# A change to a kernel

A Trainium2 kernel in raw Bass. Each change is traced through the code before it is run; then its result is given, and at the end why.

## The inputs

From the reference program:

~~~python
kernel_name = 'mk_prb_d2_jaxref_r8_25bf72'
~~~

The reference program's inputs, by name, type and shape:

~~~text
L0_attn_x: float32 [4, 256, 512]
L0_attn_Win: float32 [64, 512]
L0_attn_bin: float32 [64]
L0_attn_ln1_w: float32 [4, 64]
L0_attn_ln1_b: float32 [4, 64]
L0_attn_phz_re: float32 [4, 64]
L0_attn_phz_im: float32 [4, 64]
L0_attn_lc_re: float32 [4, 64]
L0_attn_lc_im: float32 [4, 64]
L0_attn_sc_lin: float32 [4, 64]
L0_attn_ln2_w: float32 [4, 64]
L0_attn_ln2_b: float32 [4, 64]
L0_attn_W1: float32 [4, 256, 64]
L0_attn_b1: float32 [4, 256]
L0_attn_W2: float32 [4, 64, 256]
L0_attn_b2: float32 [4, 64]
L0_attn_lnl_w: float32 [64]
L0_attn_lnl_b: float32 [64]
L0_attn_Wout: float32 [512, 64]
L0_attn_bout: float32 [512]
L0_ffn_gate_t: int32 [1792, 512]
L0_ffn_up_t: int32 [1792, 512]
L0_ffn_down_t: int32 [512, 1792]
L0_ffn_gate_s: float32 [1792]
L0_ffn_up_s: float32 [1792]
L0_ffn_down_s: float32 [512]
L1_attn_mask: int32 [512, 512]
L1_attn_weight: float32 [512, 512]
L1_attn_bias: float32 [512]
L1_ffn_U1: float32 [512, 128]
L1_ffn_V1: float32 [128, 2752]
L1_ffn_U2: float32 [1376, 128]
L1_ffn_V2: float32 [128, 512]
L1_ffn_b1: float32 [2752]
L1_ffn_b2: float32 [512]
~~~

## The kernel

This version passes the check below. Parts that the changes do not touch are left out, as marked.

~~~python
from contextlib import ExitStack
import concourse.bass as bass
from concourse import mybir
# ... lines 4 to 9 stand in the diff
AX = mybir.AxisListType
P = 128
NTOK, D = 1024, 512
NBLK = 2
BT = NTOK // NBLK
TPB = BT // P
KT = D // P
SEQ = 256
SPB = BT // SEQ
DEPTH, DIM, DFF = 4, 64, 256
FH = DFF // P
FF = 1792
FT = FF // P
# ... lines 23 to 28 stand in the diff
UNITS = 3
FIRST = 2
RING = 6
DPIECES = 4
# ... lines 33 to 37 left out
def columns(parts):
    at, n = {}, 0
    for name, width in parts:
        at[name] = n
        n += width
    return at, n
EARLY_AT, N_EARLY = columns(EARLY)
LATE_AT, N_LATE = columns(LATE)
# ... lines 46 to 49 left out
def dense_order():
# ... lines 51 to 60 left out
    hidden = [("hidden", 1, i) for i in range(IT)]
    dense += hidden[:2] + [("attn", 1, 0)] + hidden[2:]
    dense += [("attn", 1, 1), ("hidden_end", 1), ("attn", 1, 2), ("zcopy", 1), ("attn", 1, 3)]
    dense += [("out", 1, t) for t in range(TPB)]
    return dense
# ... lines 66 to 74 stand in the diff
def build_order():
    dense = dense_order()
    after = [[] for _ in dense]
    def place(slots, jobs):
        assert len(slots) == len(jobs)
        for at, job in zip(slots, jobs):
            after[int(at)].append((at, job))
    place(LOAD_AT, [[("load", i)] for i in range(2, len(CODE_LOADS))])
    place(GROW_AT, [[("grow", i)] for i in range(EARLY_GROWTHS, GROWTHS)] + [[("seed", 3)], [("turn",)]])
# ... lines 84 to 92 stand in the diff
    place(U1_CAST_AT, [[("cast", "U1", 0)]])
    place(V1_AT, [[("cast", "V1", i)] for i in range(len(V1_CHUNKS))])
# ... lines 95 to 102 left out
    order = []
# ... lines 104 to 109 left out
    for step, rest in zip(dense, after):
        order.append(step)
        for _, job in sorted(rest, key=lambda r: r[0]):
            order += job
    return order
# ... lines 115 to 123 stand in the diff
ROOTN = 16
GROWTHS = SEQ.bit_length() - 1
LAG = 3
CODE_LOADS = (("gate", 2, 6), ("up", 2, 6), ("gate", 6, 14), ("up", 6, 14), ("down", 0, 7), ("down", 7, 14))
U1_AT = 85
LOAD_AT = (1.8, 1.9, 15.7, 12.9)
GROW_AT = (0, 0, 0, 0, 0.6, 0.8)
# ... lines 131 to 137 stand in the diff
XBIAS_AT = (22.6, 29.3)
MASK_AT = (33.1, 37.8, 39.5, 41.3, 42.4)
# ... lines 140 to 165 stand in the diff
            continue
        if kind == "xt" and step[1] == 0 and step[2] >= 2:
            take(step, RING + step[2] - 2)
# ... lines 169 to 178 stand in the diff
        elif kind == "hidden":
            take(("hgate", *step[1:]))
# ... lines 181 to 186 left out
def two_layers(nc: bass.Bass, x, gate, up, down, mask, weight, v1, u2, u1, v2, params, params2, wide64,
               rows, rows64, out):
    order = build_order()
# ... lines 190 to 195 left out
    with ExitStack() as ctx:
        def sb(name, shape, dt=F32, at=ctx):
            return at.enter_context(nc.sbuf_tensor(name, shape, dt))
        def sem(name):
            return ctx.enter_context(nc.semaphore(name))
        def overlay(first, second):
            size = lambda group: sum(w * (2 if dt == F16 else 4) for _, w, dt in group)
            small, large = sorted((first, second), key=size)
            with ExitStack() as s:
                tiles = {n: s.enter_context(nc.sbuf_tensor(n, [P, w], dt)) for n, w, dt in small}
            tiles |= {n: ctx.enter_context(nc.sbuf_tensor(n, [P, w], dt)) for n, w, dt in large}
            return tiles
        X = sb("X", [P, NTOK // P, D])
        XN = sb("XN", [P, TPB, D])
        stage = sb("stage", [P, NSTAGE, D], I32)
# ... lines 211 to 224 stand in the diff
                     [("yh1", KT * BT, F32R), ("yl1", KT * BT, F32R),
                      ("acth", UNITS * BT, F32R), ("actl", UNITS * BT, F32R)])
        r3 = overlay([("downw", FT * D, F16)],
                     [("V2h", D, F32R), ("V2l", D, F32R), ("zh", BT, F32R), ("zl", BT, F32R),
                      ("bias", 2 * D, F32)])
# ... lines 230 to 237 stand in the diff
                     [("Wh", KT * D, F32R), ("Wl", KT * D, F32R)])
        U1h, U1l = sb("U1h", [P, KT * RANK], F32R), sb("U1l", [P, KT * RANK], F32R)
        silu = sb("silu", [P, UNITS, BT])
        hid = sb("hid", [P, UNITS, BT])
        tmp = sb("tmp", [P, D])
# ... lines 243 to 246 left out
        sq = [sb(f"sq{b}", [P, TPB, DIM + 1]) for b in range(NBLK)]
        wsum = sb("wsum", [P, DEPTH * FH])
# ... lines 249 to 253 left out
        rad = sb("rad", [P, DEPTH])
        warm = sb("warm", [P, 1])
# ... lines 256 to 262 stand in the diff
        yl = [tile(r0, "yl0", KT), tile(r2, "yl1", KT)]
        codes = {"gate": tile(r1, "gatew", FT), "up": tile(r1, "upw", FT), "down": tile(r3, "downw", FT)}
# ... lines 265 to 274 stand in the diff
        turned = r4["turned"][:].rearrange("p (e l t) -> p e l t", e=2, l=DEPTH)
        prod = r4["prod"][:].rearrange("p (l a t c) -> p l a t c", l=DEPTH, a=2, c=2)
# ... lines 277 to 282 left out
        def col(name, i=0, n=1):
            tile, at = (early, EARLY_AT[name]) if name in EARLY_AT else (late, LATE_AT[name])
            return tile[:, at + i:at + i + n]
        ident, twocentre = col("ident", 0, P), col("twocentre", 0, DIM)
        winT = col("win", 0, KT * DIM).rearrange("p (k d) -> p k d", k=KT)
        w2T = col("w2", 0, DEPTH * FH * DIM).rearrange("p (l h d) -> p l h d", l=DEPTH, h=FH)
# ... lines 289 to 295 stand in the diff
        stage_in = [sem(f"stage_in{i}") for i in range(NSTAGE)]
        full = [sem(f"psum_full{i}") for i in range(RING + 2)]
        dve_chain, pool_chain = sem("dve_chain"), sem("pool_chain")
        xn_ready = sem("xn_ready")
        xt_hi, xt_lo = sem("xt_hi"), sem("xt_lo")
# ... lines 301 to 311 left out
        h_full = [sem(f"h_full{b}") for b in range(NBLK)]
        ln_ready = [sem(f"ln_ready{b}") for b in range(NBLK)]
        y_ready = [sem(f"y_ready{b}") for b in range(NBLK)]
        z_ready = [sem(f"z_ready{b}") for b in range(NBLK)]
        ff_ready = [sem(f"ff_ready{b}") for b in range(NBLK)]
# ... lines 317 to 323 stand in the diff
        wo_added = [sem(f"wo_added{b}") for b in range(NBLK)]
        act_used = sem("act_used")
# ... lines 326 to 332 stand in the diff
        def wait_full(eng, key):
            bank, turn = psum_at[key]
            eng.wait_ge(full[bank], turn)
        def released(key):
# ... lines 337 to 347 stand in the diff
                "up": lambda: (hid_ready, unit(b, rest[0]) + 1),
                "down": lambda: (down_read, at),
# ... lines 350 to 357 left out
        def wait_bank(pe, key):
            bank, turn = psum_at[key]
            if turn > 1:
                pe.wait_ge(*released(tenant[bank, turn - 1]))
        def bank_of(key):
            return banks[psum_at[key][0]]
# ... lines 364 to 386 left out
        ln_count = 2 * DEPTH + 1
# ... lines 388 to 397 left out
        def _(sp):
# ... lines 399 to 436 left out
            sp.dma_start(bias, rows[2:4].partition_broadcast(P)).then_inc(bias_in, 16)
            for t in range(NTOK // P):
                sp.wait_ge(out_ready, t + 1)
                c = slice(0, D // 2) if t == NTOK // P - 1 else slice(0, D)
                sp.dma_start(out[t][:, c], X[:, t, c]).then_inc(out_done, 16)
# ... lines 442 to 444 left out
        def _(pe):
            def transpose_tile(key, ready, count):
                wait_bank(pe, key)
                pe.wait_ge(ready, count)
                for k in range(KT):
                    mm = pe.transpose(bank_of(key)[:, k * P:(k + 1) * P],
                                      XN[:, key[2], k * P:(k + 1) * P], ident)
                mm.then_inc(full_of(key), 1)
# ... lines 453 to 456 left out
            def low_rank_down(b, i):
                n = unit1(b, i)
                pe.wait_ge(hid_lo, n + 1)
                if i == 0:
                    if b == 0:
                        pe.wait_ge(part_lo, general.index(("U2", 0)) + 1)
                        pe.wait_ge(ln_ready[0], ln_count)
                    else:
                        pe.wait_ge(z_lo, 1)
                if b == 0 and i * RANK // D > 0:
                    pe.wait_ge(part_lo, general.index(("U2", i * RANK // D)) + 1)
                K, c = rows_of(i), slice(i * RANK, (i + 1) * RANK)
                mm = three_passes(banks[RING][:], [w[0:K, c] for w in split["U2"]],
# ... lines 470 to 477 stand in the diff
                for k in range(KT):
                    w = codes[kind][:, f, k * P:(k + 1) * P]
                    pe.matmul(bank_of(key)[:, c], w, xh[b][:, k, c], start=(k == 0), stop=False)
# ... lines 481 to 487 stand in the diff
            pe.wait_ge(prm_in, 16)
            for step in order:
                kind = step[0]
                if kind in ("xt", "yt"):
                    if step[0:2] == ("xt", 1):
                        transpose_tile(step, xn_act, step[2] + 1)
                    else:
                        layer = 0 if kind == "xt" else 1
# ... lines 496 to 526 stand in the diff
                    pe.wait_ge(low_ready[b], l + 1)
                    pe.wait_ge(part_lo, general.index(("W1", ((l + 1) * DFF - 1) // D)) + 1)
                    for half in range(FH):
# ... lines 530 to 533 left out
                        pe.matmul(bank_of(key)[:], W1l[:, c], xs[b], start=False,
                                  stop=True).then_inc(full_of(key), 1)
# ... lines 536 to 548 stand in the diff
                    wait_bank(pe, step)
                    pe.wait_ge(low_ready[b], DEPTH + 1)
# ... lines 551 to 555 left out
                elif kind == "first":
# ... lines 557 to 560 left out
                    pe.wait_ge(xt_lo, t + 1)
                    for kind in ("gate", "up"):
                        wait_codes(pe, kind, f)
                        mm = gate_up((kind, 0, f), slice(t * P, (t + 1) * P), f)
                        if t == TPB - 1:
                            mm.then_inc(full_of((kind, 0, f)), 1)
                elif kind in ("gate", "up") and (step[1] > 0 or step[2] >= FIRST):
# ... lines 568 to 570 left out
                    pe.wait_ge(xt_lo, TPB * (b + 1))
# ... lines 572 to 640 left out
        def _(act):
            def hidden_hi(n):
# ... lines 643 to 647 left out
                else:
                    b, i = divmod(n - NBLK * FT, IT)
                    K = rows_of(i)
                    if i >= UNITS:
                        act.wait_ge(act_used, b * (IT - 1) + i - UNITS + 1)
                    act.activation(acth[0:K, n % UNITS, :], hid[0:K, n % UNITS, :],
                                   ACT.Copy).then_inc(hid_hi, 1)
            act.dma_start(X[:, 0, D // 2:D], x[0][:, D // 2:D]).then_inc(x0_in, 16)
# ... lines 656 to 660 left out
            for step in order:
                kind = step[0]
                if kind == "norm" and step[1:3] == (0, 1):
                    t = step[3]
                    act.wait_ge(nmr_ready, 1)
                    wait_full(act, ("xt", 0, t))
                    act.activation(XN[:, t, :], X[:, TPB + t, :], ACT.Identity, bias=nmr[:, 1, t:t + 1],
                                   scale=root[NBLK][:, t:t + 1]).then_inc(xn_act, 1)
                elif kind == "xt":
                    _, b, t = step
                    wait_full(act, step)
# ... lines 672 to 684 stand in the diff
                    act.activation(codes[what][:, i, :], stage[:, slot(step[1:]), :],
                                   ACT.Copy).then_inc(codes_ready["act"], 1)
                elif kind == "decay":
                    act.wait_ge(size_ready, 1)
                    act.activation(rad[:], pz[:, 3, :], ACT.Tanh).then_inc(rad_ready, 1)
                elif kind == "yt":
                    _, b, t = step
                    wait_full(act, step)
                    src = bank_of(step)[:].rearrange("p (k n) -> p k n", k=KT)
                    act.activation(yh[b][:, :, t * P:(t + 1) * P], src, ACT.Copy).then_inc(yt_hi, 1)
                elif kind == "ln":
                    b = step[1]
                    squared[b] += 1
                    act.wait_ge(h_full[b], squared[b])
                    act.activation(sq[b][:, :, 0:DIM], h[b], ACT.Square, scale=DIM ** -0.5).then_inc(sq_ready[b], 1)
# ... lines 700 to 707 stand in the diff
                        (col("lnl_w"), col("lnl_b"))
# ... lines 709 to 723 stand in the diff
                    if n >= UNITS:
                        act.wait_ge(hid_ready, n - UNITS + 1)
                    wait_full(act, step)
                    act.activation(silu[:, n % UNITS, :], bank_of(step)[:], ACT.Silu,
                                   scale=col("gate_s", f)).then_inc(silu_ready, 1)
# ... lines 729 to 732 left out
                elif kind == "u1":
                    wait_full(act, step)
                    act.activation(ph, bank_of(step)[:], ACT.Copy).then_inc(p_hi, 1)
                elif kind == "hidden":
                    _, b, i = step
                    n = unit1(b, i)
                    K = rows_of(i)
                    act.wait_ge(hid_ready, n - UNITS + 1)
                    wait_full(act, ("hgate", b, i))
                    act.activation(silu[0:K, n % UNITS, :], bank_of(("hgate", b, i))[0:K, :], ACT.Silu,
                                   bias=col("fb_gate", i)[0:K, :]).then_inc(silu_ready, 1)
# ... lines 744 to 747 left out
                elif kind == "zcopy":
                    wait_full(act, ("zsum", step[1]))
                    act.activation(zh, banks[RING][:], ACT.Copy).then_inc(z_hi, 1)
            last = NTOK // P - 1
            act.wait_ge(out_ready, last + 1)
            act.dma_start(out[last][:, D // 2:D], X[:, last, D // 2:D]).then_inc(last_done, 16)
        @block.vector
        def _(dve):
            counts = {}
            def emit(ins, signal=dve_chain, hold=True):
                counts[id(signal)] = counts.get(id(signal), 0) + 1
                ins.then_inc(signal, 1)
                if hold:
# ... lines 761 to 772 stand in the diff
                    _, layer, b, t = step
# ... lines 774 to 786 left out
                elif kind == "norm":
# ... lines 788 to 794 left out
                    if before >= 0:
                        wait_full(dve, ("yt" if before >= NBLK else "xt", before % NBLK, t))
                    emit(dve.tensor_scalar(XN[:, t, :], X[:, n, :], mv[:, t, 0:1], root[NBLK][:, t:t + 1],
                                           ALU.subtract, ALU.mult), xn_ready)
                elif kind == "xt":
# ... lines 800 to 802 left out
                    src = bank_of(step)[:].rearrange("p (k n) -> p k n", k=KT)
                    emit(dve.tensor_tensor(xl[b][:, :, c], src, xh[b][:, :, c], ALU.subtract), xt_lo)
                elif kind == "yt":
# ... lines 806 to 808 left out
                    src = bank_of(step)[:].rearrange("p (k n) -> p k n", k=KT)
# ... lines 810 to 815 left out
                elif kind == "rows":
                    n = (DEPTH + 1) * DIM
# ... lines 818 to 833 stand in the diff
                    mini_norms[b] += 1
                    if k == 0:
                        dve.wait_ge(eps_ready, NBLK)
                    dve.wait_ge(sq_ready[b], k + 1)
                    emit(dve.tensor_reduce(var[b][:], sq[b][:], AX.X, ALU.add), var_ready[b])
                elif kind == "scale":
# ... lines 840 to 845 left out
                    else:
                        src = h[b].unsqueeze(2).to_broadcast([P, TPB, 2, DIM])
                        dst = lno[b].rearrange("p t (c d) -> p t c d", c=2)
                        by = root[b][:].unsqueeze(2).unsqueeze(3).to_broadcast([P, TPB, 2, DIM])
# ... lines 850 to 863 stand in the diff
                    elif b == 0:
                        dve.wait_ge(table_ready, l)
# ... lines 866 to 876 stand in the diff
                    c0, c1 = chunk_range(what, i)
                    src = stage[:, slot(step[1:]), 0:c1 - c0]
# ... lines 879 to 885 left out
                    else:
                        src = src.bitcast(F32)
                        if what == "V1":
                            wait_full(dve, ("up", 1, 2 * i + 1))
                        if what == "U2":
                            wait_full(dve, ("up", 1, FT - 1))
                        if what == "V2":
                            wait_full(dve, ("down", 1, TPB - 1))
# ... lines 894 to 911 left out
                elif kind == "down" and step[3] == DPIECES - 1:
                    _, b, t, _ = step
                    n = b * TPB + t
                    wait_full(dve, ("down", b, t))
                    if n == 0:
# ... lines 917 to 925 stand in the diff
                    wait_full(dve, step)
# ... lines 927 to 931 left out
                elif kind == "hidden":
                    _, b, i = step
                    n = unit1(b, i)
                    K = rows_of(i)
# ... lines 936 to 946 left out
                elif kind == "out":
# ... lines 948 to 950 left out
                    wait_full(dve, ("attn", b, t))
                    emit(dve.tensor_tensor(X[:, n, :], X[:, n, :], bank_of(("attn", b, t))[:],
                                           ALU.add), out_ready)
        @block.gpsimd
        def _(pool):
# ... lines 956 to 959 left out
                pool.wait_ge(pool_chain, done[0])
# ... lines 961 to 967 stand in the diff
            rooted = [0] * NBLK + [0]
# ... lines 969 to 973 left out
            for step in order:
                kind = step[0]
                if kind == "seed" and step[1] == 0:
                    re, im = col("re", 0, DEPTH), col("im", 0, DEPTH)
                    s2, whole, inv, size, zero, re1, im1, c1 = (pz[:, i, :] for i in range(8))
# ... lines 979 to 1060 left out
                elif kind == "hidden":
                    n = unit1(step[1], step[2])
                    K = rows_of(step[2])
# ... lines 1064 to 1073 left out
                elif kind == "cast" and step[1:] in general:
# ... lines 1075 to 1078 left out
                    pool.tensor_tensor(lo[:, c0:c1], stage[:, slot(step[1:]), 0:c1 - c0].bitcast(F32),
                                       hi[:, c0:c1].bitcast(F32), ALU.subtract).then_inc(part_lo, 1)
def kernel(**inputs):
# ... lines 1082 to 1085 left out
    A = {k[8:]: v for k, v in a.items() if k.startswith("L0_attn_")}
    tern = {k[7:]: v for k, v in a.items() if k.startswith("L0_ffn_")}
    low = {k[7:]: v for k, v in a.items() if k.startswith("L1_ffn_")}
# ... lines 1089 to 1096 left out
    eye = np.eye(DIM, dtype=np.float32)
# ... lines 1098 to 1104 stand in the diff
        "re": both(A["phz_re"]), "im": both(A["phz_im"]),
# ... lines 1106 to 1146 left out
~~~

## The check

Each version is built for the chip and then run in the instruction-level simulator with its race detector on. The run must end, and the outputs must be finite and agree with the reference within bounds. A version can fail by a data race, a semaphore race, a deadlock, NaN or inf, wrong values, a read of memory that it has not written, or a refusal by the build. The simulator fills memory that was never written with NaN and refuses most reads of bytes that still belong to an earlier tile.

## Change 1, to the kernel above

~~~diff
--- before.py
+++ after.py
@@ -4,6 +4,7 @@
 F32 = mybir.dt.float32
 F32R = mybir.dt.float32r
 F16 = mybir.dt.float16
+BF16 = mybir.dt.bfloat16
 I32 = mybir.dt.int32
 ALU = mybir.AluOpType
 ACT = mybir.ActivationFunctionType
@@ -23,6 +24,9 @@
 INTER, RANK = 1376, 128
 IT = -(-INTER // P)
 MB = 32
+QUAD = 32
+ROWPARTS = 3
+HSCALE = DIM
 EPS = 1e-5
 FIRST_LOADS = 4
 NSTAGE = 5
@@ -66,9 +70,10 @@
 def chain(b):
     jobs = [[("win", b), ("ln", b)], [("scale", b)]]
     for l in range(DEPTH):
-        jobs += [[("t1", b, l)], [("scan", b, l)], [("z", b, l), ("ln", b)], [("scale", b)], [("t3", b, l)],
-                 [("low", b)], [("w1", b, l)], [("w2", b, l), ("ln", b)], [("scale", b)]]
-    return jobs + [[("tf", b)], [("low", b)], [("wo", b, 0), ("wo", b, 1)], [("wo", b, 2), ("wo", b, 3)]]
+        jobs += [[("t1", b, l)], [("scan", b, l)], [("zhigh", b, l)], [("zlow", b, l)], [("z", b, l), ("ln", b)],
+                 [("scale", b)], [("t3", b, l)], [("low", b, l)], [("w1", b, l)], [("wlow", b, l)],
+                 [("w2", b, l), ("ln", b)], [("scale", b)]]
+    return jobs + [[("tf", b)], [("low", b, DEPTH)], [("wo", b, 0), ("wo", b, 1)], [("wo", b, 2), ("wo", b, 3)]]
 def norm_big(layer, b):
     return ([[("stats", layer, b, t)] for t in range(TPB)] + [[("root", layer, b, 0, TPB)]]
             + [[("norm", layer, b, t)] for t in range(TPB)])
@@ -84,9 +89,9 @@
     place(LN_AT, norm_big(0, 1))
     place(TABLE_AT, [[("table", l)] for l in range(DEPTH)])
     place(XT_AT, [[("xt", 1, t)] for t in range(TPB)])
-    place(XCOPY_AT, [[("xcopy", 1, t)] for t in range(TPB)])
+    place(PREP_AT, [[("rowparts",)], [("winparts",)]])
     place(W1_AT, [[("cast", "W1", i)] for i in range(DEPTH * DFF // D)])
-    place(W2_AT, [[("centre", "w2")]])
+    place(W2_AT, [[("centre", "w2"), ("w2parts",)]])
     place(WOUT_AT, [[("cast", "Wout", 0)]])
     place(XBIAS_AT, [[("xbias", b)] for b in range(NBLK)])
     place(MASK_AT, [[("cast", "mask", k)] for k in range(KT)] + [[("maskones",)]])
@@ -115,9 +120,12 @@
 PROLOGUE = ((("stats", 0), ("stats", 1), ("load", 0), ("norm", 0), ("seed", 0), ("stats", 2), ("norm", 1), ("seed", 1)),
             (("xt", 0), ("codes", 0), ("norm", 2), ("seed", 2), ("stats", 3), ("grow", 0)),
             (("xt", 1), ("codes", 1), ("first", 0, 0), ("norm", 3), ("load", 1), ("grow", 1)),
-            (("xt", 2), ("rows", 0), ("first", 0, 1), ("xcopy", 0), ("first", 1, 0), ("grow", 2), ("grow", 3)),
-            (("xt", 3), ("centre", 0), ("first", 1, 1), ("xcopy", 1), ("first", 2, 0), ("first", 2, 1), ("xcopy", 2),
-             ("first", 3, 0), ("first", 3, 1), ("xcopy", 3)))
+            (("xt", 2), ("rows", 0), ("first", 0, 1), ("first", 1, 0), ("grow", 2), ("grow", 3)),
+            (("xt", 3), ("centre", 0), ("first", 1, 1), ("first", 2, 0), ("first", 2, 1), ("first", 3, 0), ("first", 3, 1)))
+WORK = {"gate": 4096, "up": 4096, "first": 2048, "down": 1792, "xt": 1024, "yt": 1024, "t1": 1024, "t3": 1024,
+        "tf": 1024, "win": 4400, "z": 800, "w1": 2048, "w2": 2600, "wo": 1024, "u1": 6144, "hidden": 4608,
+        "hidden_end": 4608, "attn": 6144, "out": 1536}
+DRAIN = 2800
 EARLY_GROWTHS = 4
 WARM = 15
 FILL = 3
@@ -131,7 +139,7 @@
 LN_AT = (0, 0, 0, 0, 0.4, 2.2, 4.7, 6.7, 8.4)
 TABLE_AT = (5.1, 5.4, 6.1, 10.4)
 XT_AT = (4.3, 5.8, 8.0, 9.5)
-XCOPY_AT = (5.3, 7.4, 8.7, 10.0)
+PREP_AT = (0.1, 0.2)
 W1_AT = (5.8, 7.4)
 W2_AT = (8.6,)
 WOUT_AT = (32.2,)
@@ -140,26 +148,35 @@
 U1_CAST_AT = (45.3,)
 V1_AT = (48.1, 52.0, 56.9, 60.1, 65.6, 68.0)
 U2_AT = (73.0, 73.8, 75.3)
-CHAIN_AT = ((1.6, 5.3, 7.5, 7.5, 10.1, 11.4, 13.4, 14.2, 15.2, 17.4, 19.2, 21.4, 21.5, 26.1, 27.3, 28.9, 30.2, 32.6, 34.6, 35.5, 37.2, 37.9, 41.6, 44.4, 45.5, 45.8, 47.7, 50.0, 51.2, 53.7, 55.4, 58.2, 59.1, 61.0, 62.4, 63.7, 66.1, 69.6, 72.0, 73.1, 74.6, 75.5), (12.3, 14.4, 15.7, 16.3, 18.1, 19.6, 23.3, 24.5, 26.1, 27.3, 29.3, 31.3, 32.4, 35.0, 37.3, 38.6, 38.7, 41.5, 42.0, 44.7, 46.0, 46.0, 50.3, 52.9, 53.6, 54.6, 55.1, 58.3, 60.2, 61.3, 64.2, 66.7, 68.6, 69.5, 72.8, 74.4, 75.3, 76.1, 78.2, 78.7, 82.0, 82.5))
+CHAIN_AT = ((1.6, 5.3, 7.5, 7.5, 8.8, 9.3, 10.1, 11.4, 13.4, 14.2, 15.2, 16.5, 17.4, 19.2, 21.4, 21.5, 23.8, 24.7, 26.1, 27.3, 28.9, 30.2, 32.6, 33.8, 34.6, 35.5, 37.2, 37.9, 39.8, 40.5, 41.6, 44.4, 45.5, 45.8, 47.7, 49.1, 50.0, 51.2, 53.7, 55.4, 56.8, 57.4, 58.2, 59.1, 61.0, 62.4, 63.7, 65.1, 66.1, 69.6, 72.0, 73.1, 74.6, 75.5), (12.3, 14.4, 15.7, 16.3, 17.2, 17.6, 18.1, 19.6, 23.3, 24.5, 26.1, 26.8, 27.3, 29.3, 31.3, 32.4, 33.7, 34.2, 35.0, 37.3, 38.6, 38.7, 41.5, 41.8, 42.0, 44.7, 46.0, 46.0, 48.1, 49.0, 50.3, 52.9, 53.6, 54.6, 55.1, 57.0, 58.3, 60.2, 61.3, 64.2, 65.5, 66.0, 66.7, 68.6, 69.5, 72.8, 74.4, 74.9, 75.3, 76.1, 78.2, 78.7, 82.0, 82.5))
 WMASK_AT = (67.6, 69.3, 75.7, 75.9)
 W_AT = (82.3, 83.1, 85.4, 87.1)
 LN1_AT = ((76.0, 76.1, 76.1, 76.9, 76.9, 78.0, 78.4, 78.4, 78.4, 80.2, 81.0, 81.3, 82.1), (82.0, 86.3, 87.4, 90.0, 90.1, 91.6, 92.9, 93.4, 94.6, 95.5, 96.4, 97.7, 98.8))
 YBIAS_AT = ((99.7, 103.0, 104.8, 108.7), (111.4, 116.1, 128.2, 128.7))
 V2_AT = (88.4,)
 def place_psum(order):
-    where, turns, n = {}, [0] * (RING + 2), 0
-    open_bank = None
+    begins, clock = {}, 0
+    for step in order:
+        begins[step] = clock
+        clock += WORK.get(step[0], 0)
+    def free_at(key):
+        kind, b, *rest = (*key, 0)[:4] if len(key) > 1 else (*key, 0)
+        last = {"t1": ("zlow", b, *rest[:1]), "t3": ("low", b, *rest[:1]), "tf": ("low", b, DEPTH),
+                "w1": ("wlow", b, *rest[:1]), "attn": ("out", b, *rest[:1]),
+                "down": ("down", b, *rest[:1], DPIECES - 1), "hgate": ("hidden", b, *rest[:1]),
+                "hup": ("hidden", b, *rest[:1])}.get(kind, key)
+        return begins.get(last, 0) + WORK.get(last[0], 0) + DRAIN
+    where, turns, free = {}, [0] * (RING + 2), [0] * RING
     def take(key, bank=None):
-        nonlocal n
         if bank is None:
-            n += n % RING == open_bank
-            bank = n % RING
-            n += 1
+            bank = min(range(RING), key=lambda i: (free[i], i))
+            free[bank] = free_at(key)
         turns[bank] += 1
         where[key] = (bank, turns[bank])
     for f in range(FIRST):
         for kind in ("gate", "up"):
             take((kind, 0, f))
+            free[where[kind, 0, f][0]] = begins["first", TPB - 1, f] + DRAIN
     for step in order:
         kind = step[0]
         if kind in ("gate", "up") and step[1] == 0 and step[2] < FIRST:
@@ -169,10 +186,8 @@
         elif kind in ("xt", "yt", "t1", "t3", "tf", "wo", "maskones", "gate", "up", "u1"):
             take(step)
         elif kind == "down":
-            key = ("down", *step[1:3])
             if step[3] == 0:
-                take(key)
-            open_bank = where[key][0] if step[3] < DPIECES - 1 else None
+                take(("down", *step[1:3]))
         elif kind == "w1":
             for half in range(FH):
                 take((*step, half))
@@ -211,14 +226,15 @@
         early, late = sb("early", [P, N_EARLY]), sb("late", [P, N_LATE])
         W1h, W1l = sb("W1h", [P, DEPTH * DFF], F32R), sb("W1l", [P, DEPTH * DFF], F32R)
         Wouth, Woutl = sb("Wouth", [P, D], F32R), sb("Woutl", [P, D], F32R)
-        onesr = sb("onesr", [P, P], F32R)
+        ones = sb("ones", [P, P], BF16)
         bc = sb("bc", [P, 2, D])
-        rowhl = sb("rowhl", [P, DEPTH + 1, DIM], F32R)
-        r0 = overlay([("XT", KT * BT, F32), ("xh0", KT * BT, F16), ("xl0", KT * BT, F16)],
+        rowp = sb("rowp", [P, DEPTH + 1, DIM], BF16)
+        centre16 = sb("centre16", [P, DIM], F16)
+        r0 = overlay([("xh0", KT * BT, F16), ("xl0", KT * BT, F16), ("winp", 2 * KT * DIM, F16),
+                      ("w2p", 2 * DEPTH * FH * DIM, F16)],
                      [("yh0", KT * BT, F32R), ("yl0", KT * BT, F32R)])
         r5 = overlay([("xh1", KT * BT, F16), ("xl1", KT * BT, F16)], [("U2h", IT * RANK, F32R)])
-        r6 = overlay([(f"uscan{b}", BT, F32) for b in range(NBLK)],
-                     [(f"xs{b}", BT, F32R) for b in range(NBLK)])
+        xs = [sb(f"xs{b}", [P, BT], F32R)[:] for b in range(NBLK)]
         r1 = overlay([("gatew", FT * D, F16), ("upw", FT * D, F16)],
                      [("V1h", FT * D // 2, F32R), ("V1l", FT * D // 2, F32R)])
         r2 = overlay([("hidh", FT * BT, F16), ("hidl", FT * BT, F16)],
@@ -230,8 +246,8 @@
         U2l = sb("U2l", [P, IT * RANK], F32R)
         mini = []
         for b in range(NBLK):
-            mini += [(f"lno{b}", TPB * P, F32), (f"ymini{b}", BT, F32),
-                     (f"yff{b}", FH * BT, F32)]
+            mini += [(f"lno{b}", TPB * P, F32), (f"sh{b}", BT, F16), (f"sl{b}", BT, F16),
+                     (f"yffh{b}", FH * BT, F16), (f"yffl{b}", FH * BT, F16)]
         r4 = overlay(mini + [("rot", DEPTH * SEQ, F32), ("rot_t", 2 * SEQ, F32),
                              ("fine", DEPTH * 2 * (ROOTN + 1), F32), ("coarse", DEPTH * 2 * (ROOTN + 1), F32),
                              ("turned", 2 * DEPTH * ROOTN, F32), ("prod", DEPTH * 2 * ROOTN, F32)],
@@ -256,7 +272,8 @@
         msum = sb("msum", [P, KT * D // MB])
         m01 = sb("m01", [P, KT * D // MB])
         tile = lambda group, name, a: group[name][:].rearrange("p (a n) -> p a n", a=a)
-        XT = tile(r0, "XT", KT)
+        winp = r0["winp"][:].rearrange("p (i k d) -> p i k d", i=2, k=KT)
+        w2p = r0["w2p"][:].rearrange("p (i l h d) -> p i l h d", i=2, l=DEPTH, h=FH)
         xh = [tile(r0, "xh0", KT), tile(r5, "xh1", KT)]
         xl = [tile(r0, "xl0", KT), tile(r5, "xl1", KT)]
         yh = [tile(r0, "yh0", KT), tile(r2, "yh1", KT)]
@@ -265,10 +282,8 @@
         hidh, hidl = tile(r2, "hidh", FT), tile(r2, "hidl", FT)
         acth, actl = tile(r2, "acth", UNITS), tile(r2, "actl", UNITS)
         lno = [tile(r4, f"lno{b}", TPB) for b in range(NBLK)]
-        ymini = [r4[f"ymini{b}"][:] for b in range(NBLK)]
-        uscan = [r6[f"uscan{b}"][:] for b in range(NBLK)]
-        xs = [r6[f"xs{b}"][:] for b in range(NBLK)]
-        yff = [tile(r4, f"yff{b}", FH) for b in range(NBLK)]
+        sh, sl = ([r4[f"{n}{b}"][:] for b in range(NBLK)] for n in ("sh", "sl"))
+        yffh, yffl = ([tile(r4, f"{n}{b}", FH) for b in range(NBLK)] for n in ("yffh", "yffl"))
         rot = r4["rot"][:].rearrange("p (l t) -> p l t", l=DEPTH)
         rot_t = r4["rot_t"][:].rearrange("p (a t) -> p a t", a=2)
         fine, coarse = (r4[n][:].rearrange("p (l t c) -> p l t c", l=DEPTH, c=2) for n in ("fine", "coarse"))
@@ -289,7 +304,8 @@
         DOWN_S, BOUT = range(2)
         bias = tile(r3, "bias", 2)
         banks = [ctx.enter_context(nc.psum_tensor(f"bank{i}", [P, D], F32)) for i in range(RING + 2)]
-        h = [banks[RING + b][:, 0:TPB * DIM].rearrange("p (t d) -> p t d", t=TPB) for b in range(NBLK)]
+        hrow = [banks[RING + b][:, 0:TPB * DIM] for b in range(NBLK)]
+        h = [hrow[b].rearrange("p (t d) -> p t d", t=TPB) for b in range(NBLK)]
         x_in = [sem(f"x_in{t}") for t in range(NTOK // P)]
         prm_in, late_in, bc_in, row64_in = sem("prm_in"), sem("late_in"), sem("bc_in"), sem("row64_in")
         bias_in = sem("bias_in")
@@ -317,7 +333,10 @@
         eps_ready = sem("eps_ready")
         size_ready, rad_ready = sem("size_ready"), sem("rad_ready")
         tables_ready, table_ready = sem("tables_ready"), sem("table_ready")
-        xt_copied = sem("xt_copied")
+        centre_ready = sem("centre_ready")
+        scan_done = [sem(f"scan_done{b}") for b in range(NBLK)]
+        scan_hi = [sem(f"scan_hi{b}") for b in range(NBLK)]
+        ff_exact = [sem(f"ff_exact{b}") for b in range(NBLK)]
         p_hi, p_lo, z_hi, z_lo = sem("p_hi"), sem("p_lo"), sem("z_hi"), sem("z_lo")
         out_ready, out_done, last_done, x0_in = sem("out_ready"), sem("out_done"), sem("last_done"), sem("x0_in")
         down_read = sem("down_read")
@@ -326,7 +345,7 @@
         low_ready = [sem(f"low_ready{b}") for b in range(NBLK)]
         xn_act, nmr_ready, neg_ready = sem("xn_act"), sem("nmr_ready"), sem("neg_ready")
         row_ready, ones_ready = sem("row_ready"), sem("ones_ready")
-        win_centred, w2_centred = sem("win_centred"), sem("w2_centred")
+        win_parted, w2_parted = sem("win_parted"), sem("w2_parted")
         sq_ready = [sem(f"sq_ready{b}") for b in range(NBLK)]
         var_ready = [sem(f"var_ready{i}") for i in range(NBLK + 1)]
         root_ready = [sem(f"root_ready{i}") for i in range(NBLK + 1)]
@@ -337,11 +356,11 @@
             kind, b, *rest = key if len(key) > 1 else (*key, 0)
             at = b * TPB + (rest[0] if rest else 0) + 1
             return {
-                "xt": lambda: (xt_copied, at),
+                "xt": lambda: (xt_lo, at),
                 "yt": lambda: (yt_lo, at),
-                "t1": lambda: (y_ready[b], 2 * rest[0] + 1),
-                "t3": lambda: (y_ready[b], 2 * rest[0] + 2),
-                "tf": lambda: (y_ready[b], 2 * DEPTH + 1),
+                "t1": lambda: (z_ready[b], rest[0] + 1),
+                "t3": lambda: (low_ready[b], rest[0] + 1),
+                "tf": lambda: (low_ready[b], DEPTH + 1),
                 "w1": lambda: (ff_ready[b], FH * rest[0] + rest[1] + 1),
                 "wo": lambda: (wo_added[b], rest[0] + 1),
                 "gate": lambda: (silu_ready, unit(b, rest[0]) + 1),
@@ -470,8 +489,8 @@
                                   [a[0:K, n % UNITS, :] for a in (acth, actl)], i == 0, i == IT - 1)
                 return mm.then_inc(full[RING] if i == IT - 1 else act_used, 1)
             def add_row(b, i, first):
-                pe.matmul(banks[RING + b][:, 0:TPB * DIM], onesr[:],
-                          rowhl[:, i:i + 1, :].to_broadcast([P, TPB, DIM]),
+                n = ROWPARTS * QUAD
+                pe.matmul(hrow[b], ones[0:n, :], rowp[0:n, i:i + 1, :].to_broadcast([n, TPB, DIM]),
                           start=first, stop=False, skip_group_check=True)
             def gate_up(key, c, f):
                 kind, b = key[0:2]
@@ -481,7 +500,7 @@
                     mm = pe.matmul(bank_of(key)[:, c], w, xl[b][:, k, c], start=False, stop=(k == KT - 1))
                 return mm
             def constants():
-                pe.matmul(banks[0][:], onesr[:], onesr[:, 0:1].to_broadcast([P, D]), start=True, stop=True)
+                pe.matmul(banks[0][:], ones[:], ones[:, 0:1].to_broadcast([P, D]), start=True, stop=True)
             pe.wait_ge(ones_ready, 1)
             for _ in range(WARM):
                 constants()
@@ -496,31 +515,34 @@
                         transpose_tile(step, xn_ready, (layer + step[1]) * TPB + step[2] + 1)
                 elif kind == "win":
                     b = step[1]
-                    pe.wait_ge(xt_copied, TPB * (b + 1))
-                    pe.wait_ge(win_centred, 1)
+                    pe.wait_ge(xt_lo, TPB * (b + 1))
+                    pe.wait_ge(win_parted, 1)
                     pe.wait_ge(row_ready, 1)
                     add_row(b, DEPTH, True)
                     for t in range(TPB):
                         for k in range(KT):
-                            mm = pe.matmul(h[b][:, t, :], XT[:, k, t * P:(t + 1) * P], winT[:, k, :],
-                                           start=False, stop=False, skip_group_check=True)
+                            for tokens, w in ((xh, 0), (xl, 0), (xh, 1)):
+                                mm = pe.matmul(h[b][:, t, :], tokens[b][:, k, t * P:(t + 1) * P],
+                                               winp[:, w, k, :], start=False, stop=False,
+                                               skip_group_check=True)
                     mm.then_inc(h_full[b], 1)
                 elif kind in ("t1", "t3", "tf"):
                     b = step[1]
                     count = DEPTH * 2 + 1 if kind == "tf" else 2 * step[2] + (1 if kind == "t1" else 2)
                     wait_bank(pe, step)
                     pe.wait_ge(ln_ready[b], count)
-                    rows_out = P if kind == "t1" else DIM
+                    n = P if kind == "t1" else DIM
                     for t in range(TPB):
-                        mm = pe.transpose(bank_of(step)[0:rows_out, t * P:(t + 1) * P],
-                                          lno[b][:, t, 0:rows_out], ident)
+                        mm = pe.transpose(bank_of(step)[0:n, t * P:(t + 1) * P], lno[b][:, t, 0:n], ident)
                     mm.then_inc(full_of(step), 1)
                 elif kind == "z":
                     _, b, l = step
                     pe.wait_ge(z_ready[b], l + 1)
+                    pe.wait_ge(centre_ready, 1)
                     for t in range(TPB):
-                        mm = pe.matmul(h[b][:, t, :], ymini[b][:, t * P:(t + 1) * P], twocentre,
-                                       start=False, stop=False, skip_group_check=True)
+                        for part in (sh, sl):
+                            mm = pe.matmul(h[b][:, t, :], part[b][:, t * P:(t + 1) * P], centre16[:],
+                                           start=False, stop=False, skip_group_check=True)
                     mm.then_inc(h_full[b], 1)
                 elif kind == "w1":
                     _, b, l = step
@@ -536,13 +558,14 @@
                 elif kind == "w2":
                     _, b, l = step
                     pe.wait_ge(ff_ready[b], FH * (l + 1))
-                    pe.wait_ge(w2_centred, 1)
+                    pe.wait_ge(w2_parted, 1)
                     add_row(b, l, False)
                     for t in range(TPB):
                         for half in range(FH):
-                            mm = pe.matmul(h[b][:, t, :], yff[b][:, half, t * P:(t + 1) * P],
-                                           w2T[:, l, half, :], start=False, stop=False,
-                                           skip_group_check=True)
+                            for part, w in ((yffh, 0), (yffl, 0), (yffh, 1)):
+                                mm = pe.matmul(h[b][:, t, :], part[b][:, half, t * P:(t + 1) * P],
+                                               w2p[:, w, l, half, :], start=False, stop=False,
+                                               skip_group_check=True)
                     mm.then_inc(h_full[b], 1)
                 elif kind == "wo":
                     _, b, t = step
@@ -672,13 +695,9 @@
                     src = bank_of(step)[:].rearrange("p (k n) -> p k n", k=KT)
                     c = slice(t * P, (t + 1) * P)
                     act.activation(xh[b][:, :, c], src, ACT.Copy).then_inc(xt_hi, 1)
-                elif kind == "xcopy":
-                    _, b, t = step
-                    if b == 1 and t == 0:
-                        act.wait_ge(h_full[0], 1)
-                    act.wait_ge(xt_lo, b * TPB + t + 1)
-                    src = bank_of(("xt", b, t))[:].rearrange("p (k n) -> p k n", k=KT)
-                    act.activation(XT[:, :, t * P:(t + 1) * P], src, ACT.Copy).then_inc(xt_copied, 1)
+                elif kind == "winparts":
+                    act.wait_ge(late_in, 16)
+                    act.activation(centre16[:], twocentre, ACT.Copy).then_inc(centre_ready, 1)
                 elif kind == "cast" and step[1:] in ternary["act"]:
                     _, what, i = step
                     landed(act, step[1:])
@@ -700,8 +719,12 @@
                 elif kind == "t1":
                     _, b, l = step
                     wait_full(act, step)
-                    act.activation(ymini[b], bank_of(step)[:], ACT.Silu, bias=col("ln1_b", l),
+                    act.activation(bank_of(step)[:], bank_of(step)[:], ACT.Silu, bias=col("ln1_b", l),
                                    scale=col("ln1_w", l)).then_inc(y_ready[b], 1)
+                elif kind == "zhigh":
+                    _, b, l = step
+                    act.wait_ge(scan_done[b], l + 1)
+                    act.activation(sh[b], bank_of(("t1", b, l))[:], ACT.Copy).then_inc(scan_hi[b], 1)
                 elif kind in ("t3", "tf"):
                     b = step[1]
                     w, c = (col("ln2_w", step[2]), col("ln2_b", step[2])) if kind == "t3" else \
@@ -709,15 +732,17 @@
                     wait_full(act, step)
                     half = bank_of(step)[0:DIM, :]
                     act.activation(xs[b][0:DIM, :], half, ACT.Identity, bias=c[0:DIM, :], scale=w[0:DIM, :])
-                    act.activation(ymini[b][DIM:P, :], half, ACT.Identity,
+                    act.activation(half, half, ACT.Identity,
                                    bias=c[0:DIM, :], scale=w[0:DIM, :]).then_inc(y_ready[b], 1)
                 elif kind == "w1":
                     _, b, l = step
                     for half in range(FH):
                         key = (*step, half)
                         wait_full(act, key)
-                        act.activation(yff[b][:, half, :], bank_of(key)[:], ACT.Silu,
-                                       bias=col("b1", l * FH + half)).then_inc(ff_ready[b], 1)
+                        bias_ = col("b1", l * FH + half)
+                        act.activation(yffh[b][:, half, :], bank_of(key)[:], ACT.Silu, bias=bias_)
+                        act.activation(bank_of(key)[:], bank_of(key)[:], ACT.Silu,
+                                       bias=bias_).then_inc(ff_exact[b], 1)
                 elif kind == "gate":
                     _, b, f = step
                     n = unit(b, f)
@@ -761,12 +786,11 @@
                     dve.wait_ge(signal, counts[id(signal)])
             def less_mean(rows, total, signal=dve_chain):
                 emit(dve.tensor_reduce(total, rows, AX.X, ALU.add))
-                emit(dve.scalar_tensor_tensor(out=rows, in0=total.unsqueeze(2).to_broadcast(list(rows.shape)),
-                                              scalar=-1.0 / DIM, in1=rows, op0=ALU.mult, op1=ALU.add),
-                     signal)
-            emit(dve.memset(onesr[:].bitcast(F32), 1.0 / DIM), ones_ready)
+                emit(dve.scalar_tensor_tensor(out=rows, in0=rows, scalar=float(HSCALE),
+                                              in1=total.unsqueeze(2).to_broadcast(list(rows.shape)),
+                                              op0=ALU.mult, op1=ALU.subtract), signal)
+            emit(dve.memset(ones[:], 1.0 / QUAD), ones_ready)
             mini_norms = [0] * NBLK
-            lows = [0] * NBLK
             for step in order:
                 kind = step[0]
                 if kind == "stats":
@@ -818,16 +842,29 @@
                     raw = tmp[:, 0:n].rearrange("p (l d) -> p l d", d=DIM)
                     dve.wait_ge(row64_in, 16)
                     less_mean(raw, wsum[0:P, 0:DEPTH + 1])
-                    emit(dve.tensor_copy(rowhl[:], raw))
-                    emit(dve.tensor_tensor(rowhl[DIM:P, :, :], raw[DIM:P, :, :],
-                                           rowhl[DIM:P, :, :].bitcast(F32), ALU.subtract), row_ready)
+                elif kind == "rowparts":
+                    raw = tmp[:, 0:(DEPTH + 1) * DIM].rearrange("p (l d) -> p l d", d=DIM)
+                    parts = [slice(i * QUAD, (i + 1) * QUAD) for i in range(ROWPARTS)]
+                    whole = slice(0, ROWPARTS * QUAD)
+                    emit(dve.tensor_copy(rowp[whole], raw[whole]))
+                    emit(dve.tensor_tensor(raw[whole], raw[whole], rowp[whole], ALU.subtract))
+                    emit(dve.tensor_copy(rowp[parts[1]], raw[parts[1]]), hold=False)
+                    emit(dve.tensor_copy(rowp[parts[2]], raw[parts[2]]))
+                    emit(dve.tensor_tensor(raw[parts[2]], raw[parts[2]], rowp[parts[2]], ALU.subtract))
+                    emit(dve.tensor_copy(rowp[parts[2]], raw[parts[2]]), row_ready)
+                elif kind == "winparts":
+                    emit(dve.tensor_copy(winp[:, 0], winT))
+                    emit(dve.tensor_tensor(winp[:, 1], winT, winp[:, 0], ALU.subtract), win_parted)
+                elif kind == "w2parts":
+                    emit(dve.tensor_copy(w2p[:, 0], w2T))
+                    emit(dve.tensor_tensor(w2p[:, 1], w2T, w2p[:, 0], ALU.subtract), w2_parted)
                 elif kind == "centre":
                     if step[1] == "win":
                         dve.wait_ge(late_in, 16)
-                        less_mean(winT, wsum[:, 0:KT], win_centred)
+                        less_mean(winT, wsum[:, 0:KT])
                     else:
                         less_mean(late[:, LATE_AT["w2"]:LATE_AT["w2"] + DEPTH * FH * DIM].rearrange(
-                            "p (a d) -> p a d", d=DIM), wsum[:], w2_centred)
+                            "p (a d) -> p a d", d=DIM), wsum[:])
                 elif kind == "ln":
                     b = step[1]
                     k = mini_norms[b]
@@ -850,14 +887,23 @@
                         emit(dve.tensor_tensor(dst, src, by, ALU.mult), ln_ready[b])
                 elif kind == "low":
                     b = step[1]
-                    lows[b] += 1
-                    dve.wait_ge(y_ready[b], 2 * lows[b] if lows[b] <= DEPTH else 2 * DEPTH + 1)
-                    emit(dve.tensor_tensor(xs[b][DIM:P, :], ymini[b][DIM:P, :],
-                                           xs[b][0:DIM, :].bitcast(F32), ALU.subtract), low_ready[b])
+                    dve.wait_ge(y_ready[b], 2 * step[2] + 2 if step[2] < DEPTH else 2 * DEPTH + 1)
+                    exact = bank_of(("t3", b, step[2]) if step[2] < DEPTH else ("tf", b))[0:DIM, :]
+                    emit(dve.tensor_tensor(xs[b][DIM:P, :], exact, xs[b][0:DIM, :].bitcast(F32),
+                                           ALU.subtract), low_ready[b])
+                elif kind == "zlow":
+                    _, b, l = step
+                    dve.wait_ge(scan_hi[b], l + 1)
+                    emit(dve.tensor_tensor(sl[b], bank_of(("t1", b, l))[:], sh[b], ALU.subtract), z_ready[b])
+                elif kind == "wlow":
+                    _, b, l = step
+                    for half in range(FH):
+                        dve.wait_ge(ff_exact[b], FH * l + half + 1)
+                        emit(dve.tensor_tensor(yffl[b][:, half, :], bank_of(("w1", b, l, half))[:],
+                                               yffh[b][:, half, :], ALU.subtract), ff_ready[b])
                 elif kind == "scan":
                     _, b, l = step
-                    y = ymini[b].rearrange("p (s t) -> p s t", s=SPB)
-                    u = uscan[b].rearrange("p (s t) -> p s t", s=SPB)
+                    y = bank_of(("t1", b, l))[:].rearrange("p (s t) -> p s t", s=SPB)
                     turn = rot[:, l, :].unsqueeze(1).to_broadcast([P, SPB, SEQ])
                     if l == 0:
                         dve.wait_ge(rad_ready, 1)
@@ -866,11 +912,11 @@
                     dve.wait_ge(y_ready[b], 2 * l + 1)
                     emit(dve.tensor_tensor(y, y, turn, ALU.mult))
                     for s in range(SPB):
-                        emit(dve.tensor_tensor_scan(u[:, s, :], rad[:, l:l + 1].to_broadcast([P, SEQ]),
+                        emit(dve.tensor_tensor_scan(y[:, s, :], rad[:, l:l + 1].to_broadcast([P, SEQ]),
                                                     y[:, s, :], scan0[:, l:l + 1], ALU.mult, ALU.add),
                              hold=s == SPB - 1)
-                    emit(dve.scalar_tensor_tensor(out=y, in0=u, scalar=col("scl", l), in1=turn,
-                                                  op0=ALU.mult, op1=ALU.mult), z_ready[b])
+                    emit(dve.scalar_tensor_tensor(out=y, in0=y, scalar=col("scl", l), in1=turn,
+                                                  op0=ALU.mult, op1=ALU.mult), scan_done[b])
                 elif kind == "cast" and step[1:] not in ternary["act"]:
                     _, what, i = step
                     landed(dve, step[1:])
@@ -917,9 +963,9 @@
                         dve.wait_ge(bc_in, 16)
                     if t == 0:
                         dve.wait_ge(x_biased, TPB * (b + 1))
-                    emit(dve.tensor_tensor(tmp[:], bank_of(("down", b, t))[:], bc[:, DOWN_S, :],
-                                           ALU.mult), down_read)
-                    emit(dve.tensor_tensor(X[:, n, :], X[:, n, :], tmp[:], ALU.add))
+                    whole = bank_of(("down", b, t))[:]
+                    emit(dve.tensor_tensor(whole, whole, bc[:, DOWN_S, :], ALU.mult))
+                    emit(dve.tensor_tensor(X[:, n, :], X[:, n, :], whole, ALU.add), down_read)
                 elif kind == "wo":
                     _, b, t = step
                     n = b * TPB + t
@@ -961,7 +1007,7 @@
             link(pool.memset(powers[:, 0, :], -0.5))
             link(pool.memset(powers[:, 1, :], 0.5))
             for b in range(NBLK):
-                pool.memset(sq[b][:, :, DIM:DIM + 1], EPS).then_inc(eps_ready, 1)
+                pool.memset(sq[b][:, :, DIM:DIM + 1], EPS * HSCALE ** 2).then_inc(eps_ready, 1)
             for start in (fine, coarse):
                 link(pool.memset(start[:, :, 0, 0:1], 1.0))
                 link(pool.memset(start[:, :, 0, 1:2], 0.0))
@@ -1098,7 +1144,7 @@
     parts = {
         "ident": np.eye(P, dtype=np.float32),
         "blockones": np.kron(np.eye(P // MB), np.ones((MB, MB))).astype(np.float32),
-        "twocentre": np.concatenate([eye, eye]) - np.float32(1 / DIM),
+        "twocentre": HSCALE * np.concatenate([eye, eye]) - np.float32(HSCALE / DIM),
         "sign": np.repeat(np.array([[1.0], [-1.0]], np.float32), DIM, axis=0),
         "gate_s": tiles(tern["gate_s"], FT), "up_s": tiles(tern["up_s"], FT),
         "ln1_w": both(A["ln1_w"]), "ln1_b": both(A["ln1_b"]),
~~~

### Trace

1. Hunks in order.
- BF16, `QUAD=32`, `ROWPARTS=3`, `HSCALE=64`.
- `chain` gains `zhigh`, `zlow`, `wlow` and an index on `low`; `PREP_AT` replaces `XCOPY_AT`; `w2parts` added; `xcopy` leaves the prologue.
- `WORK`/`DRAIN` and longer `CHAIN_AT`; `place_psum` picks the bank with the smallest predicted free time.
- Tiles: `ones` bf16, `rowp`, `centre16`, `winp`, `w2p`, `sh`, `sl`, `yffh`, `yffl`; `XT`, `ymini`, `uscan`, `yff` go.
- Semaphores: `centre_ready`, `scan_done`, `scan_hi`, `ff_exact`, `win_parted`, `w2_parted`; releases of `xt`, `t1`, `t3`, `tf` change.
- PE: `win`, `z`, `w2`, `add_row` in 16-bit parts. ACT and DVE: in-place work in PSUM for `t1`, `t3`, `tf`, `w1`, `scan`, `down`.
- `less_mean`, the epsilon and `twocentre` scaled.

2. Slot counts. `chain` gives 2 + 4*12 + 4 = 54 jobs. The second `CHAIN_AT` row also counts 54, with `w2` of layer 3 at index 48 (75.3), `tf` at 50 (78.2) and its `low` at 51 (78.7). `PREP_AT` has two slots for two jobs; `W2_AT` has one for one list. The assertion in `place` holds.

3. Scaling. `less_mean` now gives rows*64 - total = 64*(rows - mean). `twocentre` holds only 63 and -1, exact in fp16. Every contribution to `h` (rows, win, z, w2) carries 64. The square sum is then 4096 times larger and epsilon is `EPS * HSCALE ** 2`, so `h*root` is unchanged. Closed, with the unseen root taken as scale-neutral.

4. Row parts. `ones` is 1/32. Partitions 0-31 of `rowp` keep bf16(raw). Raw becomes the residual on 0-95. Partitions 32-63 take bf16(residual); 64-95 take bf16 of that, subtract it, then take the third part. The matmul over K=96 sums 32 copies of each times 1/32, which is the three-part sum. Starts 0, 32 and 64 are aligned. The one `hold=False` copy touches 32-63 only; the next hold waits on the higher chain count, before `row_ready`.

5. Does `tmp` survive from `rows` to `rowparts` at 0.1? `stats` of block 1 sits at slot 0, between them, and its lines 774 to 786 are left out. Apart from `rowparts` itself, the printed users of `tmp` are `rows` and the old `down`. Nothing printed overwrites it. `rows` and `centre` share `wsum`, but each is held and the total is consumed inside `less_mean`.

6. Overlay r0. Small group: 4096 + 4096 + 1024 + 2048 = 11264 bytes; large: 16384. So `winp` and `w2p` (8192-11263) lie under `yl0`. Does `yl0` land while `w2p` is read? The last `w2` of block 1 is at 75.3. LN1 block 0 reaches its last four slots from 80.2, and a `yt` write waits for a PE transpose issued later than that `w2`. The Trainium skill's TensorE page states that matmuls complete in program order, so the full semaphore implies the reads ended. Closed. The old maximum was 16384 too; r4's minis stay 8192 bytes per block, `xs` equals the old r6, so space does not grow.

7. `win`. `winp` is written by DVE after `centre` of "win", ending in `win_parted`. `xh` and `xl` of the block are complete at `xt_lo` = 4 or 8, since DVE computes `xl` from `xh`. `add_row(b, DEPTH, True)` opens bank 6 or 7; the `xt` tiles 2 and 3 that lived there were read before `xt_lo` 4. With `xcopy` gone, `xt_lo` is the last read of an `xt` bank. Closed.

8. `centre16`. ACT waits `late_in` 16 and copies `twocentre`; PE waits `centre_ready`. Whether `twocentre` lies in `LATE` is in left-out lines.

9. t1 cycle for b=0, l=0. PE transposes; ACT applies Silu bank to bank, `y_ready` 1. DVE waits 1, multiplies in place, scans in place for s=0 and 1 (disjoint 256 columns), waits the last, multiplies, `scan_done` 1. ACT waits it, writes `sh`, `scan_hi` 1. DVE writes `sl` = bank - `sh`, `z_ready` 1. The bank release is `z_ready` 1, after every reader. Layer 3 uses `y_ready` 7, `scan_done` 4, `z_ready` 4. Each DVE instruction has one PSUM tensor input, as the PSUM page's limit of one demands; writes there are fp32. Rewriting `sh` in layer 1 follows h_full, scale and t1, so PE's reads are over.

10. t3, tf. ACT writes `xs[0:64]`, then rewrites `half` in place, `y_ready` 2l+2 or 9. The in-place write follows an earlier ACT read of the bank, with no wait between them; the second instruction reads the PSUM input rather than the first one's output, so no read-after-write arises. `low` uses `step[2]`: 0 to 3 wait 2 to 8, DEPTH waits 9. The release `low_ready` l+1 follows the read.

11. w1. `yffh` is written from the bank, then the bank becomes exact Silu, `ff_exact` 1 and 2 (7 and 8 in layer 3). DVE writes `yffl`, `ff_ready` likewise; PE `w2` waits 2(l+1) and `w2_parted`. The unsignalled `yffh` write precedes the signalled instruction on the same FIFO queue, as with `xs`.

12. Bank choice: can PE wait for a bank whose releasing step stands later in the order? DVE might then wait for PE: a deadlock. For a taker at clock c, a bank whose last step is earlier has free at most c+2800. A bank held past a taker that does work has free at least c+2800 plus that work. The minimum therefore takes a released bank unless all six are held. Held at once: two per chain (`w1` until `wlow`), one `down`, at most five. A `w1` taking its two finds three held. In the prologue banks 0-3 go to gate/up, 4 and 5 to `xt` 0 and 1, as formerly, so `constants()` on bank 0 still meets the first tenant. A zero-work taker such as `maskones` could tie, but an older bank has a smaller value. `open_bank` is replaced by the entry for "down" pointing at the last piece.

13. `down`. The bank is scaled in place, held, added into `X`, then `down_read`. It is released after its last read; `tmp` drops out.

14. Precision. fp16 high plus low gives about 22 bits; the dropped product is low times low. `start=False` accumulation on banks 6 and 7 is kept with h columns opened by `add_row`.

15. Weighing: no fault follows from the printed lines. The riskiest new access is the long hold of the t1 bank against the greedy allocator; it closes on `free[bank] = free_at(key)` with "t1" mapped to `zlow`, and on the release `(z_ready[b], rest[0] + 1)`. What remains is `tmp` across unseen `stats` and where `twocentre` sits. Forecast: a pass.

Verdict before the run: it passes the check (chance of passing: 82 in 100).

### Result

The version passed the check.

## Why change 1 passed

A near version failed with a data race:

~~~text
PsumBankConflict: PSUM bank conflict (core 0): PE WRITE(bank6) and the earlier Activation READ(bank6) both use PSUM bank 6, partitions 0-31, and nothing orders them: the earlier instruction is Activation instruction #36 and engine PE is only synchronized with Activation instructions through #33.
Prior Instruction I-2418 : ACT Activation wait:S[h_full0]>=2 out=[dt.float32@sq0_set:[[260, 128], [65, 4], [1, 64]]] in=[dt.float32@bank6_set:[[512, 128], [1, 256]], 0, 0.125, 0] func=ActivationFunctionType.Square  update:S[sq_ready0]++1
[cut]
~~~

From that version to this one (the hunks that bear on the fault; 6 others are left out):

~~~diff
--- before.py
+++ after.py
@@ -171,13 +184,9 @@
         if kind == "xt" and step[1] == 0 and step[2] >= 2:
             take(step, RING + step[2] - 2)
-        elif kind == "t1":
-            take(step, RING + 1)
-        elif kind in ("xt", "yt", "t3", "tf", "wo", "maskones", "gate", "up", "u1"):
+        elif kind in ("xt", "yt", "t1", "t3", "tf", "wo", "maskones", "gate", "up", "u1"):
             take(step)
         elif kind == "down":
-            key = ("down", *step[1:3])
             if step[3] == 0:
-                take(key)
-            open_bank = where[key][0] if step[3] < DPIECES - 1 else None
+                take(("down", *step[1:3]))
         elif kind == "w1":
             for half in range(FH):
@@ -296,5 +305,5 @@
         bias = tile(r3, "bias", 2)
         banks = [ctx.enter_context(nc.psum_tensor(f"bank{i}", [P, D], F32)) for i in range(RING + 2)]
-        hrow = [banks[RING][:, b * TPB * DIM:(b + 1) * TPB * DIM] for b in range(NBLK)]
+        hrow = [banks[RING + b][:, 0:TPB * DIM] for b in range(NBLK)]
         h = [hrow[b].rearrange("p (t d) -> p t d", t=TPB) for b in range(NBLK)]
         x_in = [sem(f"x_in{t}") for t in range(NTOK // P)]
@@ -471,6 +480,5 @@
                     if b == 0:
                         pe.wait_ge(part_lo, general.index(("U2", 0)) + 1)
-                        for at in range(NBLK):
-                            pe.wait_ge(ln_ready[at], ln_count)
+                        pe.wait_ge(ln_ready[0], ln_count)
                     else:
                         pe.wait_ge(z_lo, 1)
~~~

The riskiest place is where the two blocks' running sums live. `hrow = [banks[RING + b][:, 0:TPB * DIM] for b in range(NBLK)]` gives block 0 bank 6 and block 1 bank 7.

Within one block, the printed waits order the engines. ACT's Square raises `sq_ready`, DVE's reduction and scale follow, and PE's next transposes wait for `ln_ready[b]`. The block's next write to `h[b]` comes after those. No such chain links block 0's Square to block 1's PE work.

The near version put both sums in `banks[RING]`, 256 columns each. Its message names Activation #36, the Square waiting `h_full0` >= 2 and reading 256 columns of bank6, against a PE write to bank6, with PE synchronized only through #33. The writer is likely block 1's `win`: in the version that passed it is placed at 12.3, after block 0's first `z` at 10.1, and the near version's slots are not printed. Disjoint columns do not help. The message enforces ordering by bank and partitions, and the PSUM page gives the same rule, per bank and quadrant.

Separate banks also let `low_rank_down` wait for `ln_ready[0]` alone, and they keep block 1's `add_row(b, DEPTH, True)` from clearing block 0's written bits. That second effect was not run.

On a chip. No chip run of this version is shown, and a pass in the simulator leaves that open.

The trace in hindsight. The forecast was right. No single step decided it on the real risk: step 1 leaves out the `hrow` hunk, and step 7 says only that `add_row` opens "bank 6 or 7", without asking whether PE and ACT from different blocks can meet in one bank. Step 9 does follow a block's handoffs soundly. Step 15 names the t1 hold as riskiest, which the near run does not bear on. Step 12's list of held banks leaves out the `attn` banks, kept until `out`, so its "at most five" was not fully counted. Steps 3, 5, 6 and 8 lean on left-out lines (root, `stats`, the `yt` slots, the table holding `twocentre`). The pass settles those doubts for the simulator only.

To carry over. When a change moves accumulators or in-place work in PSUM, list for each bank and quadrant every engine and every independent chain that touches it, and demand a wait between accesses of different engines even where their columns are disjoint.
